# A change to a kernel

A Trainium2 kernel in raw Bass. Each change is traced through the code before it is run; then its result is given, and at the end why.

## The kernel

This version passes the check below. Parts that the changes do not touch are left out, as marked.

~~~python
import math
from contextlib import ExitStack
import concourse.bass as bass
from concourse import mybir
F32 = mybir.dt.float32
F32R = mybir.dt.float32r
ALU = mybir.AluOpType
ACT = mybir.ActivationFunctionType
AX_X = mybir.AxisListType.X
P = 128
BANK = 512
def bass_adaln_ffn(
# ... lines 13 to 41 left out
):
    N, C, L = x.shape
    CD = cond_128.shape[1]
    INT = L0_ffn_up_w.shape[1]
    LAT = L0_ffn_fc1_w.shape[1]
# ... lines 47 to 49 left out
    KE, CHID = L1_cond_W2.shape[1], L1_cond_W0.shape[1]
# ... lines 51 to 53 left out
    SPT = P // C
    TILES = N // SPT
    HALVES = 2
    TPH = TILES // HALVES
    NPH = N // HALVES
    TOKH = TPH * P
    PH = L // P
    IC = INT // P
    LC = LAT // P
    G = C // CG
# ... lines 64 to 66 left out
    QKW = QW + HH
    NWIN = 3
    PADK = KT // 2
    XW = P + 2
# ... lines 71 to 77 stand in the diff
        def sb(name, shape, dt=F32, scope=ctx):
            return scope.enter_context(nc.sbuf_tensor(name, shape, dt))
        def sem(name):
            return ctx.enter_context(nc.semaphore(name))
        PS = ctx.enter_context(nc.psum_tensor("PS", [P, 8, BANK], F32))
        D = [PS[:, b, :] for b in range(4)]
        U = [PS[:, 4, :], PS[:, 5, :]]
# ... lines 85 to 90 stand in the diff
        wconv = sb("wconv", [P, NWIN, P])
        up_hi = sb("up_hi", [P, IC, PH, P], F32R)
        up_lo = sb("up_lo", [P, IC, PH, P], F32R)
        dn_hi = sb("dn_hi", [P, IC, L], F32R)
        dn_lo = sb("dn_lo", [P, IC, L], F32R)
        fc_hi = sb("fc_hi", [P, PH, LAT], F32R)
        fc_lo = sb("fc_lo", [P, PH, LAT], F32R)
        ex_hi = sb("ex_hi", [P, LC, L], F32R)
        ex_lo = sb("ex_lo", [P, LC, L], F32R)
# ... lines 100 to 104 left out
        B0 = sb("B0", [P, N * C])
        B1 = sb("B1", [P, N * C])
        BD = sb("BD", [P, TILES, P])
        H_hi = sb("H_hi", [P, PH, TOKH], F32R)
        H_lo = sb("H_lo", [P, PH, TOKH], F32R)
        tf = sb("tf", [P, 2, PH, P])
# ... lines 111 to 116 stand in the diff
        nhalf = sb("nhalf", [P, 1])
        rstd = sb("rstd", [P, TPH])
        qk_raw = sb("qk_raw", [P, 2, LC, L])
        qs = sb("qs", [P, QW])
# ... lines 121 to 125 left out
        with ExitStack() as early:
            def se(name, shape):
                return sb(name, shape, F32, early)
            c_nat = se("c_nat", [N, CD])
            cw_nat = se("cw_nat", [C, CD])
            cT = se("cT", [CD, N])
            cwT = se("cwT", [CD, C])
            fsb = se("fsb", [P, C])
            wc_nat = se("wc_nat", [C, CG, KT])
# ... lines 135 to 141 stand in the diff
            b0 = se("b0", [CHID, 1])
            b1 = se("b1", [CHID, 1])
            b2 = se("b2", [N, KE])
            h1 = se("h1", [CHID, N])
            h2 = se("h2", [CHID, N])
            att = se("att", [N, 4, KE])
            attT = se("attT", [KE, N])
            bk = se("bk", [KE, C])
        relu = sb("relu", [P, TOKH])
        ring = sb("ring", [P, NR - 1, 2, TOKH], F32R)
        with ExitStack() as later:
            wk = sb("wk", [KE, C, C], F32, later)
            prod1 = sb("prod1", [KE, N, C], F32, later)
            prod0 = sb("prod0", [CD, N, C], F32, later)
            agg = prod0[0:C]
        ring_last = sb("ring_last", [P, 2, TOKH], F32R)
        R_hi = [ring[:, 0, 0], ring[:, 1, 0], ring_last[:, 0]]
# ... lines 159 to 164 stand in the diff
            fc_raw = sb("fc_raw", [P, PH, LAT], F32, raw)
            fc2 = sb("fc2", [P, LC, L], F32, raw)
        qkT_hi = sb("qkT_hi", [P, PH, 2, QKW], F32R)
        qkT_lo = sb("qkT_lo", [P, PH, 2, QKW], F32R)
        wT_hi = sb("wT_hi", [P, PH, L], F32R)
        wT_lo = sb("wT_lo", [P, PH, L], F32R)
        bT_hi = sb("bT_hi", [P, L], F32R)
        bT_lo = sb("bT_lo", [P, L], F32R)
        w_raw = XS[:].rearrange("p n w -> p (n w)")[:, 0:PH * L].rearrange("p (c l) -> p c l", c=PH)
# ... lines 174 to 179 stand in the diff
        ld_x = [sem(f"ld_x{i}") for i in range(4)]
        ld_ex = sem("ld_ex")
        ld_fc2 = sem("ld_fc2")
        ld_up = [sem(f"ld_up{i}") for i in range(2)]
# ... lines 184 to 192 left out
        s_ones = sem("s_ones")
        s_ident = sem("s_ident")
        s_zero = sem("s_zero")
        s_gmask = sem("s_gmask")
# ... lines 197 to 209 stand in the diff
        s_c1p = sem("s_c1p")
        s_c1 = sem("s_c1")
        s_c2p = sem("s_c2p")
        s_c2 = sem("s_c2")
        s_lgp = sem("s_lgp")
        s_att = sem("s_att")
        s_aexp = sem("s_aexp")
# ... lines 217 to 222 stand in the diff
        s_B1p = sem("s_B1p")
        s_B1 = sem("s_B1")
        s_uph = sem("s_uph")
        s_up = sem("s_up")
        s_fch = sem("s_fch")
        s_fc = sem("s_fc")
# ... lines 229 to 232 left out
        s_wg = sem("s_wg")
# ... lines 234 to 236 left out
        s_tf = sem("s_tf")
# ... lines 238 to 242 left out
        s_fold = sem("s_fold")
        s_gT = sem("s_gT")
        s_gTs = sem("s_gTs")
# ... lines 246 to 251 stand in the diff
        s_latp = sem("s_latp")
        s_lats = sem("s_lats")
        s_lath = sem("s_lath")
        s_lat = sem("s_lat")
# ... lines 256 to 291 left out
        G0 = PH
        turn_at = [{2 + g: [g] for g in range(G0)},
                   {1: [G0, G0 + 1], 2: [G0 + 2], 3: [G0 + 3], 4: [G0 + 4, G0 + 5]}]
        def wg_dst(g, hi):
            what, p = wgroups[g]
            if what == "w":
                return [((wT_hi if hi else wT_lo)[:, p, :], M[g % 2])]
            if what == "b":
                return [((bT_hi if hi else bT_lo)[:], M[g % 2])]
            t = qkT_hi if hi else qkT_lo
            if what == "qk":
                return [(t[:, p, :, 0:QW], M[g % 2].rearrange("p (a q) -> p a q", a=2))]
            return [(t[:, :, a, QW:QKW],
                     M[g % 2].rearrange("p (c a q) -> p a c q", c=PH, a=2)[:, a]) for a in range(2)]
        def split_after(h, c):
            if h == 0:
# ... lines 308 to 314 stand in the diff
            return ap.unsqueeze(1).broadcast_to([ap.shape[0], n, *ap.shape[1:]])
        def down_done(eng, i):
            h, c = divmod(i, IC)
            if c == IC - 1:
                eng.wait_ge(s_ffn, TPH * (h + 1))
            else:
                eng.wait_ge(s_down, h * (IC - 1) + c + 1)
        XPARTS = [(0, 1), (1, 2), (2, TPH), (TPH, TILES)]
        def phase_copies(eng, t0, t1):
            for s in range(SPT):
# ... lines 325 to 328 left out
        def phase_copy(eng, s, j, t0, t1):
            src = X[C * s:C * (s + 1), t0:t1, :].rearrange("p t (m j) -> p t m j", j=PH)[:, :, :, j]
            a, b = t0 % TPH, (t1 - 1) % TPH + 1
            dst = XS[C * j:C * (j + 1), a * SPT:b * SPT, 1:1 + P]\
                .rearrange("p (t s) m -> p t s m", s=SPT)[:, :, s]
            if eng is nc.vector:
                return nc.vector.tensor_copy(dst, src)
            return nc.scalar.activation(dst, src, ACT.Copy)
        @block.sync
        def _(sp):
# ... lines 339 to 354 left out
            sp.dma_start(fc2[:], L0_ffn_fc2_w.rearrange("(c p) l -> p c l", p=P)).then_inc(ld_fc2, 16)
# ... lines 356 to 358 left out
            for i in range(2):
                cs = slice(i * IC // 2, (i + 1) * IC // 2)
# ... lines 361 to 366 left out
            sp.wait_ge(s_conv, TILES)
            sp.dma_start(w_raw, L1_ffn_W.rearrange("(c p) l -> p c l", p=P)).then_inc(ld_w, 16)
            sp.wait_ge(s_H, TILES)
# ... lines 370 to 373 left out
            sp.wait_ge(s_xb, TILES)
            sp.dma_start(rowb[:], L1_ffn_b.partition_broadcast(P)).then_inc(ld_b, 16)
            for T in range(TILES):
                sp.wait_ge(s_fin, T + 1)
                sp.dma_start(out_dram[:, T, :], X[:, T, :]).then_inc(s_out, 16)
            sp.wait_ge(s_out, 16 * TILES)
        @block.gpsimd
        def _(pool):
            nc.gpsimd.memset(ident[:], 0.0).then_inc(s_ident, 1)
            nc.gpsimd.memset(wc_pad[:], 0.0).then_inc(s_zero, 1)
            pool.wait_ge(s_ident, 1)
            nc.gpsimd.affine_select(out=ident[:], in_=ident[:], compare_op=ALU.not_equal, fill=1.0, base=0,
# ... lines 386 to 394 left out
            nc.gpsimd.memset(XS[:, :, XW - 1:XW], 0.0).then_inc(s_zero, 1)
            pool.wait_ge(s_cT, 1)
            nc.gpsimd.tensor_tensor(prod0[:], bcast_mid(cwT[:], N), cT[:].unsqueeze(2).broadcast_to([CD, N, C]),
                                    ALU.mult).then_inc(s_prod0, 1)
# ... lines 399 to 406 stand in the diff
                                        ALU.subtract).then_inc(s_dn, 1)
            def add_beta(T):
                if T == 0:
# ... lines 410 to 414 left out
            def norm_scale(T):
# ... lines 416 to 419 left out
                nc.gpsimd.tensor_scalar(ve[:, t:t + 1], mv[:, t, 1:2], EPS, 1.0, ALU.add, ALU.mult)\
# ... lines 421 to 428 left out
            for c in range(IC):
# ... lines 430 to 434 left out
            for T in range(TPH, TILES):
                add_beta(T)
            for T in range(TPH, TILES):
# ... lines 438 to 442 left out
        def _(act):
# ... lines 444 to 450 left out
            def split_up(c):
                act.wait_ge(ld_up[c // (IC // 2)], 16)
                nc.scalar.activation(up_hi[:, c], up_raw[:, :, c * P:(c + 1) * P], ACT.Copy).then_inc(s_uph, 1)
            def split_dn(c):
                act.wait_ge(ld_dn[c // (IC // 2)], 16)
                nc.scalar.activation(dn_hi[:, c, :], dn_raw[:, c, :], ACT.Copy).then_inc(s_dnh, 1)
            def split_H(T):
                t = T % TPH
                act.wait_ge(s_tf, T + 1)
                nc.scalar.activation(H_hi[:, :, t * P:(t + 1) * P], tf[:, T % 2], ACT.Copy).then_inc(s_Hh, 1)
            def up_relu(i):
# ... lines 462 to 464 left out
                nc.scalar.activation(relu[:], U[i % 2], ACT.Relu).then_inc(s_relu, 1)
            def up_split(i):
# ... lines 467 to 469 left out
                nc.scalar.activation(R_hi[i % NR], U[i % 2], ACT.Copy).then_inc(s_Rh, 1)
            def scale_rows(h):
                act.wait_ge(s_sbp, h + 1)
                nc.scalar.activation(sbc[:], M[0], ACT.Copy).then_inc(s_sb, 1)
            def gate_copy(h):
                act.wait_ge(s_gT, h + 1)
                if h:
                    act.wait_ge(s_lats, LC)
# ... lines 478 to 483 stand in the diff
                if g == 0:
                    act.wait_ge(s_up, IC)
                    act.wait_ge(s_dn, IC // 2)
                for dst, src in wg_dst(g, True):
                    last = nc.scalar.activation(dst, src, ACT.Copy)
# ... lines 489 to 504 stand in the diff
            nc.scalar.activation(att[:, 2, :], att[:, 1, :], ACT.Exp, accum_out=att[:, 3, 0:1]).then_inc(s_aexp, 1)
            split_H(3)
            act.wait_ge(ld_gate, 16)
            act.wait_ge(s_gatez, 1)
            nc.scalar.activation(gate_hl[:, :, 0:NE], gate[:], ACT.Copy).then_inc(s_gateh, 1)
            act.wait_ge(ld_fc, 16)
            nc.scalar.activation(fc_hi[:], fc_raw[:], ACT.Copy).then_inc(s_fch, 1)
# ... lines 512 to 533 stand in the diff
                    nc.scalar.activation(B1[:, i * BANK:(i + 1) * BANK], D[2 + i], ACT.Copy).then_inc(s_B1, 1)
            for h in range(HALVES):
                i0 = h * IC
                if h:
                    for t in range(TPH):
                        split_H(TPH + t)
                up_relu(i0)
                up_split(i0)
                gate_copy(h)
                if h == 0:
                    make_B1()
# ... lines 545 to 551 stand in the diff
                scale_rows(h)
                up_split(i0 + 2)
                for n in range(LC):
# ... lines 555 to 557 left out
                    lat_split(h * LC + n)
                for c in range(3, IC):
# ... lines 560 to 568 left out
            def y_split(T):
                t = T % TPH
                act.wait_ge(s_yb, T + 1)
                nc.scalar.activation(H_hi[:, :, t * P:(t + 1) * P],
                                     mix_bank(T), ACT.Copy).then_inc(s_Yh, 1)
            def q_copy(T):
# ... lines 575 to 577 left out
                nc.scalar.activation(qs[:], QK[T % 2][0][:, 0:QW], ACT.Copy).then_inc(s_q, 1)
# ... lines 579 to 582 left out
            def hw_split(T):
# ... lines 584 to 586 left out
                nc.scalar.activation(hwT_hi[:, T % 2], QK[T % 2][0][:, 0:P], ACT.Copy).then_inc(s_hwh, 1)
# ... lines 588 to 596 left out
            for T in range(1, TILES):
                if T + 1 < TILES:
                    q_copy(T + 1)
                hw_split(T)
                if T + 1 < TILES:
                    exp_scores(T + 1)
                if T + 3 < TILES:
                    y_split(T + 3)
        @block.vector
        def _(dve):
# ... lines 607 to 609 left out
            def split_up(c):
                dve.wait_ge(s_uph, c + 1)
                nc.vector.tensor_tensor(up_lo[:, c], up_raw[:, :, c * P:(c + 1) * P], up_hi[:, c].bitcast(F32),
                                        ALU.subtract).then_inc(s_up, 1)
            def add_ctx(T):
                dve.wait_ge(s_conv, T + 1)
                if T == 0:
                    dve.wait_ge(s_B0, 2)
                if T >= 2:
                    dve.wait_ge(s_H, T - 1)
                nc.vector.tensor_tensor(
                    tf[:, T % 2].rearrange("m p (n o) -> m n p o", o=C),
                    conv_bank(T).rearrange("m (n p o) -> m n p o", n=SPT, p=PH),
                    B0[:, T * P:(T + 1) * P].rearrange("m (n o) -> m n o", o=C).unsqueeze(2)
                    .broadcast_to([P, SPT, PH, C]), ALU.add).then_inc(s_tf, 1)
            def split_H(T):
                t = T % TPH
                dve.wait_ge(s_Hh, T + 1)
                hs = slice(t * P, (t + 1) * P)
                nc.vector.tensor_tensor(H_lo[:, :, hs], tf[:, T % 2], H_hi[:, :, hs].bitcast(F32),
                                        ALU.subtract).then_inc(s_H, 1)
            def gate_sum(h):
                dve.wait_ge(s_gp, h + 1)
                for t in range(TPH):
                    last = nc.vector.max(top[:, t], M[1][:, t * NE:(t + 1) * NE])
                last.then_inc(s_top, 1)
                dve.wait_ge(s_top, h + 1)
# ... lines 637 to 645 stand in the diff
                nc.vector.tensor_tensor(U[i % 2], U[i % 2], relu[:], ALU.mult).then_inc(s_sq, 1)
            def up_split(i):
                dve.wait_ge(s_Rh, i + 1)
                nc.vector.tensor_tensor(R_lo[i % NR], U[i % 2], R_hi[i % NR].bitcast(F32),
                                        ALU.subtract).then_inc(s_R, 1)
            def lat_scale(n):
                dve.wait_ge(s_latp, n + 1)
                dve.wait_ge(s_sb, n // LC + 1)
                b = M[(n + 1) % LC]
                nc.vector.tensor_tensor(b, b, sbc[:], ALU.mult).then_inc(s_lats, 1)
            def lat_split(n):
                dve.wait_ge(s_lath, n + 1)
                nc.vector.tensor_tensor(lat_lo[:, n % LC], M[(n + 1) % LC], lat_hi[:, n % LC].bitcast(F32),
                                        ALU.subtract).then_inc(s_lat, 1)
            def group_split(g):
                dve.wait_ge(s_wgh, g + 1)
                for (lo, src), (hi, _) in zip(wg_dst(g, False), wg_dst(g, True)):
                    last = nc.vector.tensor_tensor(lo, src, hi.bitcast(F32), ALU.subtract)
                last.then_inc(s_wg, 1)
            def norm_stats(T):
                dve.wait_ge(s_ffn, T + 1)
                nc.vector.bn_stats(st6[:, T % 2], D[T % TPH]).then_inc(s_bn, 1)
                dve.wait_ge(s_bn, T + 1)
                if T >= TPH:
                    dve.wait_ge(s_ve, T - TPH + 1)
                nc.vector.bn_aggr(mv[:, T % TPH], st6[:, T % 2]).then_inc(s_mv, 1)
                dve.wait_ge(s_mv, T + 1)
                if T == 0:
                    dve.wait_ge(ld_gb, 32)
                nc.vector.scalar_tensor_tensor(D[T % TPH], D[T % TPH], mv[:, T % TPH, 0:1], gamma[:],
                                               ALU.subtract, ALU.mult).then_inc(s_cen, 1)
            def norm_apply(T):
                dve.wait_ge(s_rstd, T + 1)
                dve.wait_ge(s_cen, T + 1)
                dve.wait_ge(s_xb, T + 1)
# ... lines 681 to 686 stand in the diff
            nc.vector.tensor_tensor(
                wc_pad[:, PH - 1:PH - 1 + KT, :].rearrange("p k (g i) -> p k g i", g=G),
                wc_nat[:].rearrange("p i k -> p k i").unsqueeze(2).broadcast_to([C, KT, G, CG]),
                gmask[:].unsqueeze(1).unsqueeze(3).broadcast_to([C, KT, G, CG]), ALU.mult).then_inc(s_wcp, 1)
            shift_copies(0)
            dve.wait_ge(s_wcT, 1)
            nc.vector.tensor_copy(wconv[:].rearrange("p a q -> p (a q)"), M[1][:, 0:NWIN * P]).then_inc(s_wconv, 1)
            dve.wait_ge(s_cTp, 1)
            nc.vector.tensor_copy(cT[:], M[0][:, 0:N])
# ... lines 696 to 701 stand in the diff
                nc.vector.tensor_tensor(B0[:, i * BANK:(i + 1) * BANK].rearrange("p (n o) -> p n o", o=C),
                                        D[i].rearrange("p (n o) -> p n o", o=C), bcast_mid(fsb[:], BANK // C),
                                        ALU.add).then_inc(s_B0, 1)
            add_ctx(0)
# ... lines 706 to 711 stand in the diff
            dve.wait_ge(s_lgp, 1)
            nc.vector.tensor_tensor(att[:, 0, :], M[0][0:N, 0:KE], b2[:], ALU.add).then_inc(s_att, 1)
            dve.wait_ge(s_att, 1)
            nc.vector.reduce_max(att[:, 3, 1:2], att[:, 0, :], AX_X).then_inc(s_att, 1)
            dve.wait_ge(s_att, 2)
            nc.vector.tensor_scalar(att[:, 1, :], att[:, 0, :], att[:, 3, 1:2], None, ALU.subtract).then_inc(s_att, 1)
            add_ctx(3)
            split_H(2)
# ... lines 720 to 722 left out
            nc.vector.tensor_scalar(att[:, 0, :], att[:, 2, :], att[:, 3, 2:3], None, ALU.mult).then_inc(s_att, 1)
            split_H(3)
            dve.wait_ge(s_gateh, 1)
            nc.vector.tensor_tensor(gate_hl[:, :, NE:2 * NE], gate[:], gate_hl[:, :, 0:NE].bitcast(F32),
                                    ALU.subtract).then_inc(s_gate, 1)
            nc.vector.tensor_tensor(fold[:], ident[0:2 * NE, 0:NE], ident[0:2 * NE, NE:2 * NE], ALU.add)\
                .then_inc(s_fold, 1)
            split_up(2)
# ... lines 731 to 746 stand in the diff
                    norm_stats(0)
                    norm_stats(1)
                    norm_apply(0)
# ... lines 750 to 766 stand in the diff
                if h == 0:
                    split_up(5)
                up_square(i0 + 2)
                up_split(i0 + 2)
                for n in range(LC):
                    if h == 0:
                        split_up(6 + n)
                    lat_scale(h * LC + n)
                    lat_split(h * LC + n)
                for c in range(3, IC):
# ... lines 777 to 786 left out
            def y_split(T):
                hs = slice(T % TPH * P, (T % TPH + 1) * P)
                dve.wait_ge(s_Yh, T + 1)
                nc.vector.tensor_tensor(H_lo[:, :, hs], mix_bank(T), H_hi[:, :, hs].bitcast(F32), ALU.subtract).then_inc(s_Y, 1)
            def scores(T):
                s = sm[:, T % 2]
                dve.wait_ge(s_q, T + 1)
                nc.vector.tensor_tensor(pr[:], QK[T % 2][1][:, 0:QW], qs[:], ALU.mult).then_inc(s_pr, 1)
# ... lines 795 to 799 left out
                nc.vector.tensor_scalar(s[:, 1, 1:2], s[:, 1, 0:1], -SCALE, None, ALU.mult).then_inc(s_nmx, 1)
            def weigh(T):
# ... lines 802 to 807 left out
                for a in range(2):
                    last = nc.vector.scalar_tensor_tensor(
                        hw[:, a * HH:(a + 1) * HH].rearrange("p (e r) -> p e r", e=EH),
                        QK[T % 2][a][:, QW:QKW].rearrange("p (e r) -> p e r", e=EH), s[:, 3, 1:2],
                        s[:, 2, a * EH:(a + 1) * EH].unsqueeze(2).broadcast_to([P, EH, R]), ALU.mult, ALU.mult)
                last.then_inc(s_hw, 1)
            def hw_split(T):
                dve.wait_ge(s_hwh, T + 1)
                nc.vector.tensor_tensor(hwT_lo[:, T % 2], QK[T % 2][0][:, 0:P], hwT_hi[:, T % 2].bitcast(F32),
                                        ALU.subtract).then_inc(s_hwT, 1)
            def finish(T):
                dve.wait_ge(s_res, T + 1)
                dve.wait_ge(s_x1b, T + 1)
                nc.vector.tensor_tensor(X[:, T, :], D[T % TPH], X[:, T, :], ALU.add).then_inc(s_fin, 1)
# ... lines 822 to 824 left out
            norm_stats(TPH)
            y_split(1)
            norm_stats(TPH + 1)
            norm_apply(TPH)
            norm_stats(TPH + 2)
            norm_apply(TPH + 1)
            norm_stats(TPH + 3)
            norm_apply(TPH + 2)
            scores(0)
            norm_apply(TPH + 3)
# ... lines 835 to 843 left out
            for T in range(1, TILES):
                if T + 1 < TILES:
                    scores(T + 1)
                hw_split(T)
                if T + 1 < TILES:
                    weigh(T + 1)
                finish(T)
                if T + 3 < TILES:
# ... lines 852 to 854 left out
        def _(pe):
            def mm3(o, lh, ll, rh, rl, start, stop):
                nc.tensor.matmul(o, lh, rh, start=start, stop=False)
# ... lines 858 to 867 stand in the diff
                                                XS[:, T % TPH * SPT + s, a:a + P], wconv[:, a],
                                                start=(a == 0), stop=(a == NWIN - 1))
                last.then_inc(s_conv, 1)
            def gate_rows(h):
                if h == 0:
                    pe.wait_ge(s_gate, 1)
# ... lines 874 to 880 stand in the diff
                last.then_inc(s_gT, 1)
            def gate_logits(h):
# ... lines 883 to 888 stand in the diff
                last.then_inc(s_gp, 1)
            def up(i, part=None):
                h, c = divmod(i, IC)
                if h == 0:
                    pe.wait_ge(s_up, c + 1)
                if part is None:
# ... lines 895 to 901 stand in the diff
                    last = mm3(U[i % 2][:, part], up_hi[:, c, p], up_lo[:, c, p], H_hi[:, p, part],
                               H_lo[:, p, part], p == 0, p == PH - 1)
                if part.stop == TOKH:
# ... lines 905 to 914 stand in the diff
                    pe.wait_ge(s_top, h + 1)
                else:
                    pe.wait_ge(s_sb, h + 1)
                if h == 0:
                    pe.wait_ge(s_fc, 1)
                for p in range(PH):
                    last = mm3(M[(n + 1) % LC], fc_hi[:, p, c * P:(c + 1) * P], fc_lo[:, p, c * P:(c + 1) * P],
                               H_hi[:, p], H_lo[:, p], p == 0, p == PH - 1)
                last.then_inc(s_latp, 1)
            def down(i):
                h, c = divmod(i, IC)
                pe.wait_ge(s_R, i + 1)
                if h == 0:
                    pe.wait_ge(s_dn, c + 1)
                for t in range(TPH):
# ... lines 930 to 936 stand in the diff
                    last = mm3(D[t], R_hi[i % NR][:, ts], R_lo[i % NR][:, ts], dn_hi[:, c], dn_lo[:, c],
                               c == 0, c == IC - 1)
                    if c == IC - 1:
# ... lines 940 to 942 left out
            def routed(h):
                pe.wait_ge(s_lat, LC * (h + 1))
                for t in range(TPH):
                    ts = slice(t * P, (t + 1) * P)
                    for c in range(LC):
                        mm3(D[t], lat_hi[:, c, ts], lat_lo[:, c, ts], ex_hi[:, c], ex_lo[:, c], False, False)
            def turn_group(g):
                what, p = wgroups[g]
                if g >= 2:
                    pe.wait_ge(s_wg, g - 1)
                if g in (0, G0):
                    pe.wait_ge(s_lat, LC * (1 if g == 0 else HALVES))
# ... lines 955 to 960 left out
                ps = slice(p * P, (p + 1) * P)
                src = {
                    "w": lambda k: w_raw[:, k, ps],
                    "qk": lambda k: qk_raw[:, k // LC, k % LC, ps],
# ... lines 965 to 967 left out
                for k in range(PH):
                    last = nc.tensor.transpose(M[g % 2][:, k * P:(k + 1) * P], src(k), ident[:])
                last.then_inc(s_wgp, 1)
            def mix(T):
                pe.wait_ge(s_x1, T + 1)
                if T < 2:
                    pe.wait_ge(s_wg, len(wgroups) - 1 + T)
                elif T < TPH:
                    pe.wait_ge(s_x1, TPH + T + 1)
                else:
                    pe.wait_ge(s_fin, T - TPH + 1)
                for p in range(PH):
                    last = nc.tensor.matmul(mix_bank(T)[:, p, :], X[:, T, p * P:(p + 1) * P], BD[:, T],
                                            start=True, stop=True)
                last.then_inc(s_yp, 1)
            def qk(T):
                ts = slice(T % TPH * P, (T % TPH + 1) * P)
# ... lines 985 to 987 left out
                for a in range(2):
                    for p in range(PH):
                        last = mm3(QK[T % 2][a][:, 0:QKW], H_hi[:, p, ts], H_lo[:, p, ts],
                                   qkT_hi[:, p, a], qkT_lo[:, p, a], p == 0, p == PH - 1)
                last.then_inc(s_qkp, 1)
            def dense(T):
                ts = slice(T % TPH * P, (T % TPH + 1) * P)
                if T < 2:
                    pe.wait_ge(s_x1, TPH + T + 1)
                for p in range(PH):
                    mm3(D[T % TPH], H_hi[:, p, ts], H_lo[:, p, ts], wT_hi[:, p], wT_lo[:, p], p == 0, False)
            def turn_hw(T):
                pe.wait_ge(s_hw, T + 1)
                nc.tensor.transpose(QK[T % 2][0][:, 0:P], hw[:], ident[:]).then_inc(s_hwp, 1)
            def combine(T):
                pe.wait_ge(s_hwT, T + 1)
                mm3(D[T % TPH], hwT_hi[:, T % 2], hwT_lo[:, T % 2], bT_hi[:], bT_lo[:], False, True)\
                    .then_inc(s_res, 1)
            def warm(n):
                for _ in range(n):
                    nc.tensor.matmul(D[3][:, 0:P], ones[:], ones[:], start=True, stop=True)
            pe.wait_ge(s_ones, 1)
            warm(WARM[0])
            pe.wait_ge(s_ident, 2)
            pe.wait_ge(s_wcp, 1)
            for a in range(NWIN):
                for p in range(PH):
                    k0 = PH - 1 + PH * a - p
                    last = nc.tensor.transpose(M[1][:, a * P + p * C:a * P + (p + 1) * C],
                                               wc_pad[:, k0:k0 + PH, :].rearrange("p k c -> p (k c)"),
                                               ident[0:C, 0:C])
            last.then_inc(s_wcT, 1)
            pe.wait_ge(ld_c, 32)
            nc.tensor.transpose(M[0][:, 0:N], c_nat[:], ident[0:N, 0:N])
            nc.tensor.transpose(M[0][:, N:N + C], cw_nat[:], ident[0:C, 0:C]).then_inc(s_cTp, 1)
            warm(WARM[1])
            pe.wait_ge(s_wconv, 1)
            pe.wait_ge(s_zero, 2)
            for t in range(2):
# ... lines 1027 to 1037 stand in the diff
            pe.wait_ge(ld_ex, 16)
            for mc in range(LC):
                for lc in range(LC):
                    last = nc.tensor.transpose(M[1][:, mc * LAT + lc * P:mc * LAT + (lc + 1) * P],
                                               exraw[:, lc, mc * P:(mc + 1) * P], ident[:])
# ... lines 1043 to 1045 left out
            conv(2)
            pe.wait_ge(s_c1, 1)
            nc.tensor.matmul(M[0][:, 0:N], W1[:], h1[:], start=True, stop=True).then_inc(s_c2p, 1)
            conv(3)
# ... lines 1050 to 1061 stand in the diff
            def mixing():
                pe.wait_ge(s_aT, 1)
                pe.wait_ge(s_E2, LC)
                wf = wk[:].rearrange("k o i -> k (o i)")
                for b in range(2):
# ... lines 1067 to 1078 stand in the diff
                    pe.wait_ge(xs_a, 4)
                    for t in range(TPH):
# ... lines 1081 to 1091 stand in the diff
                for n in range(LC):
                    latent(h * LC + n)
                for c in range(IC):
                    down(h * IC + c)
# ... lines 1096 to 1100 left out
                    if c + 3 < IC:
                        up(h * IC + c + 3)
                    for g in early_turn[-1:]:
                        turn_group(g)
                    if h and IC - 3 <= c < IC - 1:
                        mix(c - IC + 3)
# ... lines 1107 to 1114 stand in the diff
            for T in range(1, TILES):
                if T + 1 < TILES:
                    qk(T + 1)
                if T < TILES - 1:
                    turn_hw(T)
                if T + 1 < TILES:
                    dense(T + 1)
                if T == TILES - 2:
                    turn_hw(T + 1)
                combine(T)
                if T + 3 < TILES:
                    mix(T + 3)
# ... lines 1127 to 1149 left out
~~~

## The check

Each version is built for the chip and then run in the instruction-level simulator with its race detector on. The run must end, and the outputs must be finite and agree with the reference within bounds. A version can fail by a data race, a semaphore race, a deadlock, NaN or inf, wrong values, a read of memory that it has not written, or a refusal by the build. The simulator fills memory that was never written with NaN and refuses most reads of bytes that still belong to an earlier tile. The race detector takes semaphore waits and drains, with what follows from them, as order. Queue order serves between TensorE's matmuls and transposes, except in the row-tile case below; on another engine it does not order a compute instruction's write after an earlier compute instruction's read, whatever the distance. It also counts as data races, when nothing orders them, two engines on one PSUM bank and 32-partition quadrant, reads included; two matmuls from different row tiles of one tiling mode into one bank and quadrant; and two Pool instructions in which different Q7 cores both read or both write the same 16 partitions, the cores being counted from each operand's start partition. A wait on an engine's compute instruction covers its earlier compute instructions. Most reads of SBUF or PSUM bytes last written under another tensor's name are refused, padding included.

## Change 1, to the kernel above

~~~diff
--- before.py
+++ after.py
@@ -71,7 +71,7 @@
     SCALE = 1.0 / math.sqrt(DK)
     assert L == BANK and TOKH == BANK and PH == 4 and C == 32 and KT == 9 and 2 * QKW == 640
     NR = 3
-    WARM = (8, 3)
+    WARM = (13, 0)
     xt_dram = x.rearrange("(t s) c l -> (s c) t l", s=SPT)
     out_dram = out.rearrange("(t s) c l -> (s c) t l", s=SPT)
     with ExitStack() as ctx:
@@ -85,6 +85,7 @@
         M = [PS[:, 6, :], PS[:, 7, :]]
         QK = [(U[0], U[1]), (M[0], M[1])]
         ident = sb("ident", [P, P])
+        ones_r = sb("ones_r", [P, P], F32R)
         ones = sb("ones", [P, P])
         X = sb("X", [P, TILES, L])
         XS = sb("XS", [P, NPH, XW])
@@ -111,6 +112,8 @@
         sbc = sb("sbc", [P, TOKH])
         top = sb("top", [P, TPH, 8])
         ssum = sb("ssum", [P, TPH])
+        ssum_hi = sb("ssum_hi", [P, TPH], F32R)
+        ssum_lo = sb("ssum_lo", [P, TPH], F32R)
         st6 = sb("st6", [P, 2, 6])
         mv = sb("mv", [P, TPH, 2])
         ve = sb("ve", [P, TPH])
@@ -135,7 +138,6 @@
             wc_pad = se("wc_pad", [C, NWIN * PH + PH - 1, C])
             gmask = se("gmask", [C, G])
             exraw = se("exraw", [P, LC, LAT])
-            exT = se("exT", [P, LC, LAT])
             W0 = se("W0", [CD, CHID])
             W1 = se("W1", [CHID, CHID])
             W2 = se("W2", [CHID, KE])
@@ -159,6 +161,7 @@
         R_lo = [ring[:, 0, 1], ring[:, 1, 1], ring_last[:, 1]]
         lat_hi = sb("lat_hi", [P, LC, TOKH], F32R)
         lat_lo = sb("lat_lo", [P, LC, TOKH], F32R)
+        diag_hi, diag_lo = lat_hi[:, 0], lat_hi[:, 1]
         with ExitStack() as raw:
             up_raw = sb("up_raw", [P, PH, INT], F32, raw)
             dn_raw = sb("dn_raw", [P, IC, L], F32, raw)
@@ -174,6 +177,10 @@
         tflat = tf[:].rearrange("p a b c -> p (a b c)")
         a_raw = tflat[:, 0:L]
         b_raw = tflat[:, L:2 * L].rearrange("p (c e r) -> p c e r", c=PH, e=E)
+        prod0_hi, prod0_lo = (t[:, 0:2, :].rearrange("p a b -> p (a b)") for t in (H_hi, H_lo))
+        prod1_hi, prod1_lo = (dn_lo[0:KE, i:i + 2, :].rearrange("p a b -> p (a b)") for i in (0, 2))
+        fc2_hi, fc2_lo = dn_lo[:, 4:6, :], dn_lo[:, 6:8, :]
+        exT_hi, exT_lo = (t.rearrange("p (c m) -> p c m", c=LC) for t in (ex_lo[:, 0, :], ex_lo[:, 1, :]))
         ld_c = sem("ld_c")
         ld_fs = sem("ld_fs")
         ld_wc = sem("ld_wc")
@@ -197,13 +204,18 @@
         s_cTp = sem("s_cTp")
         s_cT = sem("s_cT")
         s_prod0 = sem("s_prod0")
+        s_prod0h = sem("s_prod0h")
+        s_prod0s = sem("s_prod0s")
         s_wcp = sem("s_wcp")
         s_wcT = sem("s_wcT")
         s_wconv = sem("s_wconv")
         s_B0p = sem("s_B0p")
         s_B0 = sem("s_B0")
         s_exTp = sem("s_exTp")
+        s_exTh = sem("s_exTh")
         s_exT = sem("s_exT")
+        s_fc2h = sem("s_fc2h")
+        s_fc2 = sem("s_fc2")
         s_E2p = sem("s_E2p")
         s_E2h = sem("s_E2h")
         s_E2 = sem("s_E2")
@@ -217,6 +229,8 @@
         s_aTp = sem("s_aTp")
         s_aT = sem("s_aT")
         s_prod1 = sem("s_prod1")
+        s_prod1h = sem("s_prod1h")
+        s_prod1s = sem("s_prod1s")
         s_AGp = sem("s_AGp")
         s_agg = sem("s_agg")
         s_BD = sem("s_BD")
@@ -246,6 +260,8 @@
         s_gp = sem("s_gp")
         s_top = sem("s_top")
         s_sum = sem("s_sum")
+        s_sumh = sem("s_sumh")
+        s_suml = sem("s_suml")
         s_diag = sem("s_diag")
         s_sbp = sem("s_sbp")
         s_sb = sem("s_sb")
@@ -308,7 +324,7 @@
                 return {4: [0], 5: [1], 6: [2], 7: [3]}.get(c, [])
             return {3: [G0], 4: [G0 + 1], 5: [G0 + 2], 6: [G0 + 3, G0 + 4], 7: [G0 + 5]}.get(c, [])
         def conv_bank(T):
-            return (U[0], U[1], D[2], D[3])[T] if T < TPH else U[T % 2]
+            return ((U[0], U[1], D[2], D[3]), (U[0], U[1], M[0], M[1]))[T // TPH][T % TPH]
         def mix_bank(T):
             return (M[T] if T < 2 else D[T % TPH]).rearrange("p (c t) -> p c t", c=PH)
         def bcast_mid(ap, n):
@@ -399,8 +415,19 @@
             nc.gpsimd.memset(nhalf[:], -0.5)
             nc.gpsimd.memset(gate_hl[:].bitcast(mybir.dt.uint32), 0).then_inc(s_gatez, 1)
             nc.gpsimd.memset(BD[:], 0.0).then_inc(s_zero, 1)
+            pool.wait_ge(s_fc2h, 1)
+            nc.gpsimd.tensor_tensor(fc2_lo, fc2[:], fc2_hi.bitcast(F32), ALU.subtract).then_inc(s_fc2, 1)
             pool.wait_ge(s_fch, 1)
             nc.gpsimd.tensor_tensor(fc_lo[:], fc_raw[:], fc_hi[:].bitcast(F32), ALU.subtract).then_inc(s_fc, 1)
+            pool.wait_ge(s_zero, 3)
+            pool.wait_ge(s_agg, 2)
+            pool.wait_ge(s_fc, 1)
+            for s in range(SPT):
+                if s:
+                    pool.wait_ge(s_BD, s)
+                nc.gpsimd.tensor_copy(BD[C * s:C * (s + 1), :, C * s:C * (s + 1)],
+                                      agg.rearrange("p o (t s) -> p s t o", s=SPT)[:, s]).then_inc(s_BD, 1)
+            pool.wait_ge(s_BD, SPT)
             def split_dn(c):
                 pool.wait_ge(s_dnh, c + 1)
                 nc.gpsimd.tensor_tensor(dn_lo[:, c, :], dn_raw[:, c, :], dn_hi[:, c, :].bitcast(F32),
@@ -478,6 +505,8 @@
                 nc.scalar.activation(sbc[0:2 * NE, :], M[0][0:2 * NE, :], ACT.Copy).then_inc(s_gTs, 1)
             def lat_split(n):
                 act.wait_ge(s_lats, n + 1)
+                if n == 0:
+                    act.wait_ge(s_BD, SPT)
                 nc.scalar.activation(lat_hi[:, n % LC], M[(n + 1) % LC], ACT.Copy).then_inc(s_lath, 1)
             def group_split(g):
                 act.wait_ge(s_wgp, g + 1)
@@ -489,16 +518,20 @@
                 last.then_inc(s_wgh, 1)
             for i in range(3):
                 shift_copies(i)
+            act.wait_ge(s_prod0, 1)
+            nc.scalar.activation(prod0_hi, prod0[:].rearrange("d n o -> d (n o)"), ACT.Copy).then_inc(s_prod0h, 1)
             act.wait_ge(ld_cond, 16 * 8)
             act.wait_ge(s_c1p, 1)
             nc.scalar.activation(h1[:], M[0][:, 0:N], ACT.Gelu, bias=b0[:, 0:1]).then_inc(s_c1, 1)
+            act.wait_ge(ld_fc2, 16)
+            nc.scalar.activation(fc2_hi, fc2[:], ACT.Copy).then_inc(s_fc2h, 1)
             split_H(0)
             split_up(0)
             act.wait_ge(s_c2p, 1)
             nc.scalar.activation(h2[:], M[0][:, 0:N], ACT.Gelu, bias=b1[:, 0:1]).then_inc(s_c2, 1)
             split_H(1)
             act.wait_ge(s_exTp, 1)
-            nc.scalar.activation(exT[:].rearrange("p c m -> p (c m)"), M[1], ACT.Copy).then_inc(s_exT, 1)
+            nc.scalar.activation(exT_hi.rearrange("p c m -> p (c m)"), M[1], ACT.Copy).then_inc(s_exTh, 1)
             split_up(1)
             split_H(2)
             act.wait_ge(s_att, 3)
@@ -512,22 +545,13 @@
             split_up(2)
             act.wait_ge(s_aTp, 1)
             nc.scalar.activation(attT[:], M[0][0:KE, 0:N], ACT.Copy).then_inc(s_aT, 1)
+            act.wait_ge(s_prod1, 1)
+            nc.scalar.activation(prod1_hi, prod1[:].rearrange("k n o -> k (n o)"), ACT.Copy).then_inc(s_prod1h, 1)
             for i in range(LC):
                 act.wait_ge(s_E2p, i + 1)
                 nc.scalar.activation(ex_hi[:, i, :], D[i], ACT.Copy).then_inc(s_E2h, 1)
             split_up(3)
             split_up(4)
-            def make_BD():
-                act.wait_ge(s_agg, 2)
-                act.wait_ge(s_zero, 3)
-                for b in range(2):
-                    ob = slice(b * (C // 2), (b + 1) * (C // 2))
-                    ag = agg[:, ob, :].rearrange("p o (t s) -> p s t o", s=SPT)
-                    for s in range(SPT):
-                        last = nc.scalar.activation(
-                            BD[C * s:C * (s + 1), :, C * s + b * (C // 2):C * s + (b + 1) * (C // 2)],
-                            ag[:, s], ACT.Copy)
-                last.then_inc(s_BD, 1)
             def make_B1():
                 for i in range(2):
                     act.wait_ge(s_B1p, i + 1)
@@ -545,7 +569,6 @@
                 up_relu(i0 + 1)
                 up_split(i0 + 1)
                 if h == 0:
-                    make_BD()
                     split_up(5)
                     split_dn(0)
                 up_relu(i0 + 2)
@@ -637,9 +660,14 @@
                 nc.vector.tensor_tensor(ssum[:].unsqueeze(2), top[:, :, 0:1], top[:, :, 1:2], ALU.add)\
                     .then_inc(s_sum, 1)
                 dve.wait_ge(s_sum, h + 1)
+                nc.vector.tensor_copy(ssum_hi[:], ssum[:]).then_inc(s_sumh, 1)
+                dve.wait_ge(s_sumh, h + 1)
+                nc.vector.tensor_tensor(ssum_lo[:], ssum[:], ssum_hi[:].bitcast(F32), ALU.subtract).then_inc(s_suml, 1)
+                dve.wait_ge(s_suml, h + 1)
                 for t in range(TPH):
-                    last = nc.vector.tensor_scalar(sbc[:, t * P:(t + 1) * P], ident[:], ssum[:, t:t + 1], None,
-                                                   ALU.mult)
+                    for diag, v in ((diag_hi, ssum_hi), (diag_lo, ssum_lo)):
+                        last = nc.vector.tensor_scalar(diag[:, t * P:(t + 1) * P], ident[:],
+                                                       v[:, t:t + 1].bitcast(F32), None, ALU.mult)
                 last.then_inc(s_diag, 1)
             def up_square(i):
                 dve.wait_ge(s_relu, i + 1)
@@ -681,6 +709,8 @@
                 nc.vector.scalar_tensor_tensor(X[:, T, :], D[T % TPH], rstd[:, T % TPH:T % TPH + 1], X[:, T, :],
                                                ALU.mult, ALU.add).then_inc(s_x1, 1)
             nc.vector.memset(ones[:], 1.0).then_inc(s_ones, 1)
+            dve.wait_ge(s_ones, 1)
+            nc.vector.tensor_copy(ones_r[:], ones[:]).then_inc(s_ones, 1)
             dve.wait_ge(ld_wc, 16)
             dve.wait_ge(s_zero, 1)
             dve.wait_ge(s_gmask, 3)
@@ -696,6 +726,9 @@
             nc.vector.tensor_copy(cwT[:], M[0][:, N:N + C]).then_inc(s_cT, 1)
             shift_copies(1)
             shift_copies(2)
+            dve.wait_ge(s_prod0h, 1)
+            nc.vector.tensor_tensor(prod0_lo, prod0[:].rearrange("d n o -> d (n o)"), prod0_hi.bitcast(F32),
+                                    ALU.subtract).then_inc(s_prod0s, 1)
             dve.wait_ge(ld_fs, 16)
             for i in range(2):
                 dve.wait_ge(s_B0p, i + 1)
@@ -706,6 +739,9 @@
             add_ctx(1)
             split_H(0)
             split_up(0)
+            dve.wait_ge(s_exTh, 1)
+            nc.vector.tensor_tensor(exT_lo.rearrange("p c m -> p (c m)"), M[1],
+                                    exT_hi.rearrange("p c m -> p (c m)").bitcast(F32), ALU.subtract).then_inc(s_exT, 1)
             add_ctx(2)
             split_H(1)
             split_up(1)
@@ -731,16 +767,20 @@
             dve.wait_ge(s_aT, 1)
             nc.vector.tensor_tensor(prod1[:], bcast_mid(bk[:], N), attT[:].unsqueeze(2).broadcast_to([KE, N, C]),
                                     ALU.mult).then_inc(s_prod1, 1)
+            dve.wait_ge(s_prod1h, 1)
+            nc.vector.tensor_tensor(prod1_lo, prod1[:].rearrange("k n o -> k (n o)"), prod1_hi.bitcast(F32),
+                                    ALU.subtract).then_inc(s_prod1s, 1)
             for i in range(LC):
                 dve.wait_ge(s_E2h, i + 1)
                 nc.vector.tensor_tensor(ex_lo[:, i, :], D[i], ex_hi[:, i, :].bitcast(F32),
                                         ALU.subtract).then_inc(s_E2, 1)
             split_up(3)
             split_up(4)
-            dve.wait_ge(s_AGp, 1)
-            for b in range(2):
-                nc.vector.transpose(agg[:, b * (C // 2):(b + 1) * (C // 2), :].rearrange("i o n -> i (o n)"),
-                                    D[b][0:C, :]).then_inc(s_agg, 1)
+            def turn_agg():
+                dve.wait_ge(s_AGp, 1)
+                for b in range(2):
+                    nc.vector.transpose(agg[:, b * (C // 2):(b + 1) * (C // 2), :].rearrange("i o n -> i (o n)"),
+                                        D[b][0:C, :]).then_inc(s_agg, 1)
             for h in range(HALVES):
                 i0 = h * IC
                 if h:
@@ -750,17 +790,17 @@
                     norm_stats(2)
                     norm_apply(1)
                     add_ctx(TPH)
+                    norm_apply(2)
                     split_H(TPH)
-                    norm_apply(2)
-                    add_ctx(TPH + 1)
-                    norm_stats(3)
-                    split_H(TPH + 1)
-                    norm_apply(3)
-                    for T in (TPH + 2, TPH + 3):
+                    for T in range(TPH + 1, TILES):
                         add_ctx(T)
                         split_H(T)
+                    norm_stats(3)
+                    norm_apply(3)
                 up_square(i0)
                 up_split(i0)
+                if h == 0:
+                    turn_agg()
                 gate_sum(h)
                 up_square(i0 + 1)
                 up_split(i0 + 1)
@@ -858,10 +898,10 @@
                 nc.tensor.matmul(o, lh, rl, start=False, stop=False)
                 return nc.tensor.matmul(o, ll, rh, start=False, stop=stop)
             def conv(T):
-                if T >= TPH:
+                if T == TPH:
                     pe.wait_ge(s_R, IC)
                 if T >= TPH + 2:
-                    pe.wait_ge(s_tf, T - 1)
+                    pe.wait_ge(s_wg, G0 - TILES + T + 1)
                 for s in range(SPT):
                     for a in range(NWIN):
                         last = nc.tensor.matmul(conv_bank(T)[:, s * P:(s + 1) * P],
@@ -874,7 +914,7 @@
                     pe.wait_ge(s_fold, 1)
                     pe.wait_ge(s_aT, 1)
                 else:
-                    pe.wait_ge(s_wg, G0)
+                    pe.wait_ge(s_tf, TPH + 3)
                 for p in range(PH):
                     nc.tensor.matmul(M[0], gate_hl[:, p], H_hi[:, p], start=(p == 0), stop=False)
                     last = nc.tensor.matmul(M[0], gate_hl[:, p], H_lo[:, p], start=False, stop=(p == PH - 1))
@@ -883,6 +923,8 @@
                 pe.wait_ge(s_gTs, h + 1)
                 if h == 0:
                     pe.wait_ge(s_exT, 1)
+                else:
+                    pe.wait_ge(s_tf, TILES)
                 for t in range(TPH):
                     last = nc.tensor.matmul(M[1][:, t * NE:(t + 1) * NE], sbc[0:2 * NE, t * P:(t + 1) * P],
                                             fold[:], start=True, stop=True)
@@ -895,7 +937,7 @@
                     part = slice(0, TOKH)
                 if c < 2:
                     pe.wait_ge(s_H, TPH * h + part.stop // P)
-                    pe.wait_ge(s_tf, c + 1 if h == 0 else TPH + 3 + c)
+                    pe.wait_ge(s_tf, TPH * h + c + 1)
                 if i >= 2:
                     pe.wait_ge(s_R, i - 1)
                 for p in range(PH):
@@ -905,10 +947,8 @@
                     last.then_inc(s_upp, 1)
             def scale_rows(h):
                 pe.wait_ge(s_diag, h + 1)
-                for t in range(TPH):
-                    last = nc.tensor.matmul(M[0][:, t * P:(t + 1) * P], ones[:], sbc[:, t * P:(t + 1) * P],
-                                            start=True, stop=True)
-                last.then_inc(s_sbp, 1)
+                nc.tensor.matmul(M[0], ones_r[:], diag_hi, start=True, stop=False)
+                nc.tensor.matmul(M[0], ones_r[:], diag_lo, start=False, stop=True).then_inc(s_sbp, 1)
             def latent(n):
                 h, c = divmod(n, LC)
                 if c == 0:
@@ -930,7 +970,7 @@
                     if h and c == 0:
                         pe.wait_ge(s_x1, t + 1)
                     if h == 0 and c == 0:
-                        pe.wait_ge(s_BD, 1)
+                        pe.wait_ge(s_BD, SPT)
                         pe.wait_ge(s_B1, 2)
                         pe.wait_ge(s_E2, 2)
                     ts = slice(t * P, (t + 1) * P)
@@ -1027,11 +1067,11 @@
                 pe.wait_ge(xs_v, t + 1)
                 pe.wait_ge(xs_a, t + 1)
                 conv(t)
-            pe.wait_ge(s_prod0, 1)
-            pf = prod0[:].rearrange("d n o -> d (n o)")
+            pe.wait_ge(s_prod0s, 1)
             for i in range(2):
-                nc.tensor.matmul(D[i], ones[:], pf[:, i * BANK:(i + 1) * BANK], start=True, stop=True)\
-                    .then_inc(s_B0p, 1)
+                bs = slice(i * BANK, (i + 1) * BANK)
+                nc.tensor.matmul(D[i], ones_r[:], prod0_hi[:, bs], start=True, stop=False)
+                nc.tensor.matmul(D[i], ones_r[:], prod0_lo[:, bs], start=False, stop=True).then_inc(s_B0p, 1)
             pe.wait_ge(ld_cond, 16 * 8)
             pe.wait_ge(s_cT, 1)
             nc.tensor.matmul(M[0][:, 0:N], W0[:], cT[:], start=True, stop=True).then_inc(s_c1p, 1)
@@ -1050,12 +1090,13 @@
             pe.wait_ge(s_c2, 1)
             nc.tensor.matmul(M[0][0:N, 0:KE], h2[:], W2[:], start=True, stop=True).then_inc(s_lgp, 1)
             pe.wait_ge(s_exT, 1)
-            pe.wait_ge(ld_fc2, 16)
+            pe.wait_ge(s_fc2, 1)
             pe.wait_ge(s_B0, 2)
             for lc in range(LC):
                 for mc in range(LC):
-                    last = nc.tensor.matmul(D[lc], exT[:, mc, lc * P:(lc + 1) * P], fc2[:, mc],
-                                            start=(mc == 0), stop=(mc == LC - 1))
+                    ms = slice(lc * P, (lc + 1) * P)
+                    last = mm3(D[lc], exT_hi[:, mc, ms], exT_lo[:, mc, ms], fc2_hi[:, mc], fc2_lo[:, mc],
+                               mc == 0, mc == LC - 1)
                 last.then_inc(s_E2p, 1)
             pe.wait_ge(s_att, 5)
             nc.tensor.transpose(M[0][0:KE, 0:N], att[:, 0, :], ident[0:N, 0:N]).then_inc(s_aTp, 1)
@@ -1067,12 +1108,14 @@
                     last = nc.tensor.matmul(D[b][0:N, :], attT[:], wf[:, b * BANK:(b + 1) * BANK],
                                             start=True, stop=True)
                 last.then_inc(s_AGp, 1)
-                pe.wait_ge(s_prod1, 1)
-                pf1 = prod1[:].rearrange("k n o -> k (n o)")
+            def mixing_bias():
+                pe.wait_ge(s_prod1s, 1)
                 pe.wait_ge(s_tf, TPH)
                 for i in range(2):
-                    nc.tensor.matmul(D[2 + i], ones[0:KE, :], pf1[:, i * BANK:(i + 1) * BANK],
-                                     start=True, stop=True).then_inc(s_B1p, 1)
+                    bs = slice(i * BANK, (i + 1) * BANK)
+                    nc.tensor.matmul(D[2 + i], ones_r[0:KE, :], prod1_hi[:, bs], start=True, stop=False)
+                    nc.tensor.matmul(D[2 + i], ones_r[0:KE, :], prod1_lo[:, bs], start=False, stop=True)\
+                        .then_inc(s_B1p, 1)
             for h in range(HALVES):
                 if h:
                     pe.wait_ge(xs_v, 4)
@@ -1081,11 +1124,13 @@
                         conv(TPH + t)
                 for i in (h * IC, h * IC + 1):
                     up(i, slice(0, TOKH // 2))
+                up(h * IC, slice(TOKH // 2, TOKH))
+                if h == 0:
+                    mixing_bias()
+                gate_rows(h)
+                up(h * IC + 1, slice(TOKH // 2, TOKH))
                 if h == 0:
                     mixing()
-                up(h * IC, slice(TOKH // 2, TOKH))
-                gate_rows(h)
-                up(h * IC + 1, slice(TOKH // 2, TOKH))
                 gate_logits(h)
                 up(h * IC + 2)
                 scale_rows(h)
@@ -1107,8 +1152,8 @@
             qk(0)
             qk(1)
             dense(0)
+            mix(2)
             turn_hw(0)
-            mix(2)
             dense(1)
             combine(0)
             mix(3)
~~~

### Trace

1. Hunks in order.
 - `WARM` becomes (13, 0). New `ones_r`, `ssum_hi`, `ssum_lo`. `exT` is removed from `early`.
 - `diag_hi/lo` are views of `lat_hi`. `prod0_hi/lo` are views of `H_hi/H_lo[:, 0:2]`. `prod1_*` and `fc2_*` are views of `dn_lo`. `exT_*` are views of `ex_lo`.
 - New semaphores are added. `conv_bank(6)` and `conv_bank(7)` become M[0] and M[1].
 - Pool gains `fc2_lo` and the BD copies. ACT gains `prod0_hi`, `fc2_hi`, `exT_hi`, `prod1_hi` and a `s_BD` wait, and loses `make_BD`.
 - DVE gains the lo parts, split ssum, diag in `lat_hi` and `turn_agg`; the second-half norms are reordered.
 - PE: new conv, gate and up waits, split matmuls, `mixing_bias`, a later `mixing`, and an earlier `mix(2)`.

2. Sizes. N*C = 1024, so N = 32, TILES = 8, SPT = 4, TPH = 4; IC = 8, LC = 2, LAT = 256. `H_hi[:, 0:2, :]` flattens to 1024. `dn_lo[:, i:i+2]` also gives 1024. `ex_lo[:, 0, :]` is 512 = 2*256. The shapes fit.

3. `ones_r`: PE waits only `s_ones` 1 at its start. The first read of `ones_r` follows `pe.wait_ge(s_prod0s, 1)`, a later DVE instruction, which covers the copy. The second increment sits behind DVE's own wait for the first, so no wait is ambiguous.

4. `prod0_hi/lo` against `split_H`. ACT's `split_H(0)` writes `H_hi` after `s_tf` 1. `add_ctx(0)` waits `s_B0` 2, whose adds wait `s_B0p` 1 and 2, so both matmul pairs have finished. `H_lo` follows through `s_Hh`. Ordered.

5. `exT` inside `ex_lo`. Does DVE's write of `ex_lo[:, 0, :]` overtake the lc = 1 matmuls, which still read `exT_hi` and `exT_lo`? `s_E2p` 1, behind `s_E2h` 1, proves only lc = 0. Earlier on DVE, however, stands `dve.wait_ge(s_aT, 1)`. `s_aT` follows `s_aTp`, a PE transpose issued after both lc trips, and the Trainium skill's TensorE page has matmuls completing in program order. All reads of exT are finished by then.
 M[1] has ACT then DVE as readers through `s_exTh`, and `gate_logits(0)` waits `s_exT`.

6. `fc2` and `prod1` inside `dn_lo`. Pool's `split_dn(0)` comes after `pool.wait_ge(s_agg, 2)`. That follows `s_AGp` from `mixing()`, which PE issues after `mixing_bias()` and the E2 matmuls. ACT's `split_dn` touches `dn_hi` only. `fc2_hi` is at rows 4:6 and `fc2_lo` at 6:8, apart from `prod1` at 0:4. PE waits `s_fc2`, and Pool waits `s_fc2h`. Raw fc2 is later overlaid by the transposed weights; `group_split(0)` waits `s_dn` 4, later on Pool than its fc2 read.

7. The `later` overlay. `wk`, `prod1` and `prod0` take 4096 bytes each; `ring_last`, `lat_hi` and `lat_lo` fall on them in that order. Diag writes thus land on `prod1`. Its readers are ACT (`s_prod1h`, awaited by DVE) and DVE itself, covered by the wait on `s_sum`. `agg` lies under `lat_lo`. Pool reads it for BD; ACT's `lat_split(0)` waits `s_BD` 4 and DVE's lo write waits `s_lath`. That closes it.

8. `early` shrinks by 2048 bytes, so `attT` slides down the ring. Ahead of it lie roughly 5.6 KB through `exraw`, then W0, W1, W2, biases, h1, h2 and att. With CHID of 32 or more that ends above 6144, so `attT` lies in `ring[:, 1, 0]`, which is R_hi[1]; CHID is not printed. `mixing` now reads `attT` after `up(1)`. Can ACT's `up_split(1)` overwrite it first? R_hi[1] must receive the squared U[1]; ACT's wait line is left out. `up_square(1)` comes on DVE after `turn_agg()`, which waits `s_AGp`. With the `s_sq` wait that this function needs, it is ordered. `wk` is overwritten only by chunk 2, still later.

9. Pool BD copies: output starts at 32s, input at 0, so cores differ between copies. `s_zero` 3, `s_fc` 1, `s_BD` s before each and `s_BD` 4 after the last separate them all. Views are [32, 8, 32] on both sides. Both sides are SBUF, legal for Pool.

10. Diag. The hi part has its own wait, then lo, then `s_suml`. PE reads after `s_diag`. In half 1 the `s_gp` 2 wait covers `routed(0)`'s reads of `lat_hi`. `lat_split(2)` follows `s_lats`, `s_sb`, `s_sbp`, so the diag reads are finished. Both matmul operands are F32R, and hi plus lo retains the value.

11. Second-half banks.
 - conv(4) waits `s_R` 8. conv(6) waits `s_wg` 4-8+6+1 = 3, covering group 2 on M[0]; conv(7) waits 4, covering group 3 on M[1].
 - `gate_rows(1)` waits `s_tf` 7 and `gate_logits(1)` waits 8, the reads of M[0] and M[1]. `up(8)` waits `s_tf` 5 and `up(9)` waits 6, for U[0] and U[1].
 - In the first half, D[2] and D[3] are free at `s_tf` 4 for the bias, and D[0], D[1] at `s_E2` 2. `down(0)` waits `s_BD` 4, which implies `s_agg` 2, plus `s_B1` 2.

12. Deadlock.
 - Start: DVE waits `s_exTh`; ACT first needs `s_tf` 2, already issued by DVE, and `s_c2p` from PE, with no wait back on exT. PE's `s_fc2` hangs on ACT after `s_c1p`, earlier on PE.
 - Half 0: `up(0)`, bias, gate rows, `up(1)`, mixing. DVE does chunk 0, then `turn_agg`, then `gate_sum`; ACT's `gate_copy` needs only `s_gT`. Pool needs `s_agg`, and `down` needs Pool. No cycle.
 - Half 1: `norm_stats(3)` moves behind the splits; PE needs `s_x1` 4 only at `down(8)`.
 - `mix(2)` before `turn_hw(0)` needs `s_x1` 7, set by DVE before `scores(0)`.

13. Space: permanent growth is 512 + 32 bytes before padding, and the dropped `exT` was under the ring overlay. Some allocations are not printed, so no total can be formed.

14. Weighing: no printed line leaves a fault. The riskiest new access is the DVE write of `ex_lo[:, 0, :]` over live exT halves, closed by `dve.wait_ge(s_aT, 1)`. Next is the shifted `attT`, closed by `turn_agg` ahead of `up_square(1)`. The residual risk is in the unprinted sizes and waits. The forecast is a pass.

Verdict before the run: it passes the check (chance of passing: 82 in 100).

### Result

The version passed the check.

## Why change 1 passed

A near version failed with a data race:

~~~text
RaceCondition: Single-core race (core 0)
WRITE(lat_lo) without proper synchronization with prior op READ(prod0) which is Pool instruction #20, but this WRITE is only synchronized with Pool instructions through #19.
Prior Instruction I-130 :  PL TensorCopy wait:S[s_fc]>=1 out=[dt.float32@BD_set:[[1024, 32], [128, 8], [1, 32]]] in=[dt.float32@prod0_set:[[1024, 32], [4, 8], [32, 32]]]  update:S[s_BD]++1
Current Instruction I-691 : DVE TensorTensor wait:S[s_lath]>=1 out=[dt.float32r@lat_lo_set:[[1024, 128], [1, 512]]] in=[dt.float32@PS_set+3584:[[4096, 128], [1, 512]], dt.float32@lat_hi_set:[[1024, 128], [1, 512]]] op=AluOpType.subtract  update:S[s_lat]++1
~~~

From that version to this one:

~~~diff
--- before.py
+++ after.py
@@ -506,4 +506,6 @@
             def lat_split(n):
                 act.wait_ge(s_lats, n + 1)
+                if n == 0:
+                    act.wait_ge(s_BD, SPT)
                 nc.scalar.activation(lat_hi[:, n % LC], M[(n + 1) % LC], ACT.Copy).then_inc(s_lath, 1)
             def group_split(g):
~~~

The pass rests on bytes used under two names. `later` holds `wk`, `prod1` and `prod0`, 4096 bytes each per partition. `ring_last`, `lat_hi` and `lat_lo`, also 4096 each, take the same places, so `lat_lo` lies on `prod0`, whose part `agg` the new Pool copies into `BD` read.

The near version lacks only the two lines at `n == 0` in ACT's `lat_split`. Its message names Pool I-130, an `s_BD` copy reading `prod0`, and DVE I-691, which waits `s_lath` and writes `lat_lo`. DVE was ordered with Pool only through #19, likely the `fc_lo` subtraction: PE waits `s_fc` in `latent`, and that reaches DVE through `s_latp`. The first `BD` copy is #20.

`act.wait_ge(s_BD, SPT)` stands before the `lat_hi` write that increments `s_lath`. DVE's wait on `s_lath` therefore carries all four copies. The rule is the checker's: semaphore waits, with what follows from them, count as order. In the kernel before the change, `make_BD` ran on ACT ahead of `lat_split`, so `s_lath` itself covered those reads.

On a chip. No chip run of this version is shown, and a pass in the simulator leaves that open.

The trace in hindsight. The forecast was right. Step 7 decided it, naming `agg` under `lat_lo` and the `s_BD` 4 wait.

Step 9 is false in "so cores differ between copies". Counted from each operand's start, every copy uses cores 0 and 1, reading the same 32 partitions and writing different ones. For the outputs at partitions 32, 64 and 96 the core mapping differs from that of the 128-partition Pool instructions around the copies, such as the whole-`BD` memset, the `fc_lo` subtraction and the later `split_dn`. The waits on `s_zero` 3, `s_fc` 1 and, after the last copy, `s_BD` 4 order these.

Step 8 rested on left-out sizes: CHID, which it flagged, and CD and CG, which its "roughly 5.6 KB" needs and which it did not flag. It also rested on an unprinted `s_sq` wait. Step 13 left space open. The pass settles these doubts, the deadlock question and the `ex_lo` reuse for the checker only.

To carry over. When reads of a scratch buffer move to another engine, list every tensor later laid over those bytes. For its first write, find a wait chain that includes the last moved read, since the old engine's own order no longer supplies it.
